# A change to a kernel

A Trainium2 kernel in raw Bass. Each change is traced through the code before it is run; then its result is given, and at the end why.

## The inputs

The reference program's inputs, by name, type and shape:

~~~text
L0_attn_data: float32 [8, 256, 512]
L0_attn_weight: float32 [512, 512]
L0_attn_mask: int32 [512, 512]
L0_ffn_W: float32 [512, 512]
L0_ffn_bias: float32 [512]
L0_ffn_A: float32 [16, 16, 512]
L0_ffn_Bf: float32 [16, 512, 16]
L0_ffn_coeffs: float32 [16]
L0_ffn_scales: float32 [16]
L1_attn_Wq_down: float32 [512, 64]
L1_attn_Wq_up: float32 [64, 512]
L1_attn_Wq_rope: float32 [512, 8192]
L1_attn_Wkv_down: float32 [512, 64]
L1_attn_Wk_up: float32 [64, 512]
L1_attn_Wv_up: float32 [64, 512]
L1_attn_Wk_rope: float32 [512, 64]
L1_attn_Wo: float32 [512, 512]
L1_ffn_w_gate_up: float32 [2752, 512]
L1_ffn_w_down: float32 [512, 1376]
~~~

## The kernel

This version passes the check below. Parts that the changes do not touch are left out, as marked.

~~~python
import concourse.bass as bass
from concourse import mybir
from contextlib import ExitStack
F32 = mybir.dt.float32
F32R = mybir.dt.float32r
I32 = mybir.dt.int32
ALU = mybir.AluOpType
ACT = mybir.ActivationFunctionType
AXX = mybir.AxisListType.X
P = 128
TOK, D = 2048, 512
NT = TOK // P
G = 4
GT = NT // G
GW = GT * P
DC = D // P
S = 256
# ... lines 18 to 20 left out
NI = -(-I_FF // P)
PW = 3 * D // 2
CW = 3 * D
L0_AT = 8 * CW
H = 128
HD, ROPE = 4, 64
# ... lines 27 to 33 left out
def split_products(nc, out, hi_w, lo_w, hi_x, lo_x, first, last):
    nc.tensor.matmul(out, hi_w, hi_x, start=first, stop=False)
    nc.tensor.matmul(out, lo_w, hi_x, start=False, stop=False)
    return nc.tensor.matmul(out, hi_w, lo_x, start=False, stop=last)
def build(nc, x, wT, mwT, maskT, a_er, b_er, coef, scal, bias, ffw, wdown, wqu, wku, wvu, wrope, wo, out):
    ctx = ExitStack()
    with ctx:
        def sem(name):
            return ctx.enter_context(nc.semaphore(name))
        def sbuf(stack, name, shape, dt):
            return stack.enter_context(nc.sbuf_tensor(name, shape, dt))
        x_mid = nc.dram_tensor("x_mid", (NT, P, D), F32).ap()
        exq = nc.dram_tensor("exq", (H, EX, TOK), F32).ap()
        exk = nc.dram_tensor("exk", (H, EX, TOK), F32).ap()
        att = nc.dram_tensor("att", (H, HD + 1, TOK), F32).ap()
        psum = ctx.enter_context(nc.psum_tensor("psum", [P, 8 * 512], F32))
        def bank(n):
            return psum[:, 512 * n:512 * n + 512]
        ident = sbuf(ctx, "ident", [P, P], F32)
        stat = sbuf(ctx, "stat", [P, GT, 6], F32)
        mv = sbuf(ctx, "mv", [P, GT, 2], F32)
        rstd = sbuf(ctx, "rstd", [P, GT], F32)
        nbias = sbuf(ctx, "nbias", [P, GT], F32)
        veps = sbuf(ctx, "veps", [P, GT], F32)
# ... lines 58 to 70 stand in the diff
        s_scal = sbuf(setup, "s_scal", [P, 2], F32)
        s_bias = sbuf(setup, "s_bias", [1, D], F32)
        s_ones = sbuf(setup, "s_ones", [1, P], F32)
        s_bd = sbuf(setup, "s_bd", [P, P], F32)
        s_cnt = sbuf(setup, "s_cnt", [P, DC * D // MB], F32)
        s_keep = sbuf(setup, "s_keep", [P, DC * D // MB], F32)
        setup.close()
        XTH = sbuf(set_a, "XTH", [P, DC, GW], F32R)
        XTL = sbuf(set_a, "XTL", [P, DC, GW], F32R)
# ... lines 80 to 106 stand in the diff
        b_wdl = sbuf(set_b, "b_wdl", [P, DC, 2 * P], F32R)
        b_x = PB[:, :, :].rearrange("p a (t d) -> p a t d", t=GT)
        b_wd = VST[:, :, :, :].rearrange("p a b c -> p (a b c)")
        b_kt = X2[:, 0, 0, :]
        b_up = (WUP[:, 0, :], WUP[:, 1, :], OSB[:, 0:2, :].rearrange("p a b -> p (a b)"))
        b_uph = tuple(X2[:, n // 2, n % 2, :] for n in (1, 2, 3))
        b_upl = tuple(X2[:, n // 2, n % 2, :] for n in (4, 5, 6))
        b_cq, b_ckv = WRH[:, 1, :], WRL[:, 1, :]
        b_eh = X1[:, 0:2, :, :].rearrange("p a b n -> p (a b) n")
        b_el = X1[:, 2:4, :, :].rearrange("p a b n -> p (a b) n")
        set_b.close()
        x_loaded = [sem(f"x_loaded{g}") for g in range(G)]
        loaded = dict((n, sem("loaded_" + n)) for n in ("updates", "bias", "mask", "wT", "mw"))
        setup_done = sem("setup_done")
        wts = dict((n, sem(n)) for n in ("w_ready", "b_ready", "cnt_ready", "cnt_sum", "keep_ready", "upd_done",
                                         "weff_done", "mw_done", "wh_done", "bias_bc", "ident0", "ident_done",
                                         "consts_done"))
        def half(W, n):
            return W[:, L0_AT + n * DC * D:L0_AT + (n + 1) * DC * D]
        with nc.Block() as block:
            @block.sync
            def _(sp):
                for dst, src, signal in ((s_coef[:, :], coef, "updates"), (s_scal[:, :], scal, "updates"),
# ... lines 130 to 132 left out
                    sp.dma_start(dst, src).then_inc(loaded[signal], 16)
# ... lines 134 to 143 left out
            def _(dve):
# ... lines 145 to 150 left out
                nc.vector.tensor_tensor(s_coef[:, :], s_coef[:, :], s_scal[:, :], ALU.mult).then_inc(wts["w_ready"], 1)
                dve.wait_ge(wts["w_ready"], 1)
                for k in range(2):
                    nc.vector.tensor_scalar(s_b[:, k, :], s_b[:, k, :], s_coef[:, k:k + 1], None,
                                            ALU.mult).then_inc(wts["b_ready"], 1)
# ... lines 156 to 184 left out
            def _(pe):
# ... lines 186 to 188 left out
                for c in range(DC):
                    for k in range(2):
                        last = nc.tensor.matmul(bank(c), s_a[:, k, P * c:P * (c + 1)], s_b[:, k, :], start=(k == 0),
# ... lines 192 to 197 left out
        NORM = ("stat_step", "waited", "var", "rstd", "stats", "normed", "transposed", "high", "low")
        FFN = ("raw_high", "raw_read", "split", "products", "residual", "gate_up", "gated", "hidden", "hidden_high",
               "hidden_low", "down", "stored")
        def dense_sems(tag, names):
            return dict((n, sem(tag + n)) for n in names)
        def tp_bank(t):
            return bank(4 + (t + 2) % 4)
        def moments(dve, s, n, srcs):
            for t in range(GT):
                nc.vector.bn_stats(stat[:, t, :], srcs[t]).then_inc(s["stat_step"], 1)
            dve.wait_ge(s["stat_step"], n * (2 * GT) + GT)
            dve.sem_inc(s["waited"], 1)
            for t in range(GT):
                nc.vector.bn_aggr(mv[:, t, :], stat[:, t, :]).then_inc(s["stat_step"], 1)
            dve.wait_ge(s["stat_step"], n * (2 * GT) + 2 * GT)
            nc.vector.tensor_scalar(veps[:, :], mv[:, :, 1], EPS, None, ALU.add).then_inc(s["var"], 1)
        def offsets(dve, s, n):
            dve.wait_ge(s["rstd"], n + 1)
            nc.vector.scalar_tensor_tensor(out=nbias[:, :], in0=mv[:, :, 0], scalar=-1.0, in1=rstd[:, :],
                                           op0=ALU.mult, op1=ALU.mult).then_inc(s["stats"], 1)
        def inverse_root(pool, s, n):
            pool.wait_ge(s["var"], n + 1)
            if n > 0:
                pool.wait_ge(s["normed"], GT * n)
            nc.gpsimd.tensor_tensor(rstd[:, :], veps[:, :], minus_half[:, :], ALU.pow).then_inc(s["rstd"], 1)
        def normalise(act, s, n, group, t, src, dst, wait_slot):
            act.wait_ge(s["stats"], group + 1)
            if wait_slot:
                act.wait_ge(s["transposed"], n - 1)
            nc.scalar.activation(dst, src, ACT.Identity, bias=nbias[:, t:t + 1],
                                 scale=rstd[:, t:t + 1]).then_inc(s["normed"], 1)
        def transpose(pe, s, n, t, src, wait_bank):
            pe.wait_ge(s["normed"], n + 1)
            if wait_bank is not None:
                pe.wait_ge(s["low"], wait_bank)
            for c in range(DC):
                last = nc.tensor.transpose(tp_bank(t)[:, P * c:P * (c + 1)], src[:, P * c:P * (c + 1)], ident[:, :])
            last.then_inc(s["transposed"], 1)
        def chunks(ap):
            return ap.rearrange("p (c n) -> p c n", c=DC)
# ... lines 238 to 243 stand in the diff
        def xt(W, t):
            return W[:, :, P * t:P * (t + 1)]
        def xtile(T):
            return X[:, bass.ds(T, 1), :].rearrange("p a d -> p (a d)")
        def linear_pe(pe, s, m, w):
            def product(t):
                pe.wait_ge(s["low"], m + (t + 1))
                if not isinstance(m, int) or m + t >= 4:
                    pe.wait_ge(s["residual"], m + (t - 3))
                for c in range(DC):
                    wh, wl = (half(W, w)[:, D * c:D * (c + 1)] for W in (WH, WL))
                    last = split_products(nc, bank(t), XTH[:, c, P * t:P * (t + 1)], XTL[:, c, P * t:P * (t + 1)], wh,
                                          wl, c == 0, c == DC - 1)
                last.then_inc(s["products"], 1)
# ... lines 258 to 268 left out
        def linear_dve(dve, s, m, n, T, T_later, bias_at):
            dve.wait_ge(s["normed"], m + GT)
            offsets(dve, s, n + 1)
            for t in range(GT):
# ... lines 273 to 275 left out
                else:
                    residual(s, t, T, 0.5, s["acc"])
                    dve.wait_ge(s["acc"], bias_at + (t + 1))
                    nc.vector.tensor_tensor(xtile(T + t), xtile(T + t), bias_half[:, :],
                                            ALU.add).then_inc(s["residual"], 1)
                if t == 2 and T_later is not None:
                    dve.wait_ge(s["residual"], m + 1)
# ... lines 283 to 286 left out
        def residual(s, t, T, factor, signal):
            nc.vector.scalar_tensor_tensor(out=xtile(T + t), in0=bank(t), scalar=factor, in1=xtile(T + t),
                                           op0=ALU.mult, op1=ALU.add).then_inc(signal, 1)
        def gate_up(pe, s, m, g, i):
# ... lines 291 to 295 left out
            for k in range(2):
                for c in range(DC):
                    a = i * CW + k * D + c * P
                    last = split_products(nc, bank(4 + 2 * (i % 2) + k), WH[:, a:a + P], WL[:, a:a + P], XTH[:, c, :],
                                          XTL[:, c, :], c == 0, c == DC - 1)
            last.then_inc(s["gate_up"], 1)
        def down(pe, s, m, g, i, wait_banks):
# ... lines 303 to 306 left out
            for t in range(GT):
                hh, hl = (W[:, i % 2, P * t:P * (t + 1)] for W in (HH, HL))
                last = split_products(nc, bank(t), hh, hl, WH[:, a:a + D], WL[:, a:a + D], i == 0, i == NI - 1)
# ... lines 310 to 344 left out
        def ffn_dve(dve, s, m, g, ln, n, T, T_next, ahead, prior):
            for i in range(NI):
# ... lines 347 to 349 left out
                nc.vector.tensor_tensor(HF[:, :], bank(5 + 2 * (i % 2)), SG[:, :], ALU.mult).then_inc(s["hidden"], 1)
                if ahead and i == 4:
                    dve.wait_ge(s["residual"], prior)
                    moments(dve, s, n, [xtile(T_next + t) for t in range(GT)])
                if ahead and i == 5:
                    dve.wait_ge(s["normed"], ln)
# ... lines 356 to 359 left out
                nc.vector.tensor_tensor(HL[:, i % 2, :], HF[:, :], HH[:, i % 2, :],
                                        ALU.subtract).then_inc(s["hidden_low"], 1)
# ... lines 362 to 370 left out
        def load_pieces(sp, s, todo, raw_in):
            for n, (src, _, width, _) in enumerate(todo):
                if n >= 2:
                    sp.wait_ge(s["raw_read"], n - 1)
                sp.dma_start(RAW[:, n % 2, 0:width], src).then_inc(raw_in[n % 2], 16)
        def split_piece(pool, s, raw_in, n, piece):
            _, a, width, chunk = piece
            raw = RAW[:, n % 2, 0:width]
            pool.wait_ge(raw_in[n % 2], 16 * (n // 2 + 1))
            nc.gpsimd.tensor_scalar(WH[:, a:a + width], raw, 1.0, 1.0, ALU.mult, ALU.mult).then_inc(s["raw_high"], 1)
            pool.wait_ge(s["raw_high"], n + 1)
            nc.gpsimd.tensor_tensor(WL[:, a:a + width], raw, WH[:, a:a + width], ALU.subtract).then_inc(s["raw_read"], 1)
            if chunk is not None:
                pool.wait_ge(s["raw_read"], n + 1)
                pool.sem_inc(s["split"], 1)
        sa = dense_sems("a_", NORM + FFN + ("acc", "consts"))
        raw_in = [sem(f"a_raw_in{n}") for n in range(2)]
        todo = [p for i in range(NI) for p in pieces(i)]
# ... lines 389 to 403 stand in the diff
                for n in range(LG):
                    inverse_root(pool, sa, n + 1)
                    if n * CW < L0_AT:
                        for k in (2 * n, 2 * n + 1):
                            split_piece(pool, sa, raw_in, k, todo[k])
                pool.wait_ge(sa["products"], FF0)
                for k in range(2 * L0_AT // CW, len(todo)):
# ... lines 411 to 416 stand in the diff
                    transpose(pe, sa, t, t, XN[:, t % 2, :], None)
                for layer, w in enumerate(LAYERS):
                    m0 = layer * NT
                    if layer == 0:
                        linear_pe(pe, sa, 0, w)
                    with pe.Fori(int(layer == 0), G) as g:
                        linear_pe(pe, sa, g * GT + m0, w)
                with pe.Fori(0, G - 1) as g:
                    ffn_pe(pe, sa, g * GT + FF0, g, g * GT + (FF0 + GT), True)
# ... lines 426 to 434 stand in the diff
                        linear_act(act, sa, g * GT + m0, g + G * layer, (g + 1) % G * GT)
                with act.Fori(0, G - 1) as g:
                    ffn_act(act, sa, g * GT + FF0, g, g * GT + (FF0 + GT), g + (LG + 1), g * GT + GT, True)
                ffn_act(act, sa, FF0 + NT - GT, G - 1, 0, 0, 0, False)
            @block.vector
            def _(dve):
                dve.wait_ge(setup_done, 3)
                dve.wait_ge(x_loaded[0], 16)
                nc.vector.memset(minus_half[:, :], -0.5).then_inc(sa["consts"], 1)
                dve.wait_ge(sa["consts"], 1)
                moments(dve, sa, 0, [X[:, t, :] for t in range(GT)])
                offsets(dve, sa, 0)
                dve.wait_ge(x_loaded[1], 16)
                moments(dve, sa, 1, [X[:, GT + t, :] for t in range(GT)])
                for t in range(GT):
                    low_half(dve, sa, t, t, xt(XTL, t), xt(XTH, t))
                for g in range(2, G):
                    dve.wait_ge(x_loaded[g], 16)
                for layer, w in enumerate(LAYERS):
                    m0, last = layer * NT, layer == len(LAYERS) - 1
                    bias_at = None if w else (layer // 2) * NT
                    with dve.Fori(0, G - int(last)) as g:
                        linear_dve(dve, sa, g * GT + m0, g + G * layer, g * GT, (g + 2) % G * GT,
                                   None if bias_at is None else g * GT + bias_at)
                    if last:
                        linear_dve(dve, sa, m0 + NT - GT, G * layer + G - 1, NT - GT, None, bias_at + NT - GT)
# ... lines 461 to 473 stand in the diff
        def all_stored(eng):
# ... lines 475 to 506 stand in the diff
                    for r, src in rows:
                        sp.wait_ge(sp1["ex_high" if src is eh else "ex_low"], NEX * g + n + 1)
                        sp.dma_start(ex[32 * c:32 * (c + 1), HD * r:HD * (r + 1), GW * g:GW * (g + 1)],
                                     src.bitcast(F32)).then_inc(ex_stored[n % NSLOT], 16)
# ... lines 511 to 544 stand in the diff
                    if k >= NSLOT:
# ... lines 546 to 633 stand in the diff
        ex_in = [sem(f"m_ex_in{n}") for n in range(G)]
        row_in = [sem(f"m_row_in{n}") for n in range(2)]
        sums_out = [sem(f"m_sums_out{n}") for n in range(G)]
        TURN = 8
        TURNS = UNITS // TURN
        ST = (psum[:, 0:1024], psum[:, 1024:2048])
        MX = (bank(4), bank(5))
        QR = bank(6)
        AUX = bank(7)
        PVO, TR = AUX[:, 0:S], AUX[0:8, S:S + P]
# ... lines 644 to 666 left out
        def sync_step(sp, i, k):
            tg, pair = k % G, i * 2 + k // G
            if active(i, k, 0):
                if tg == 0 and more_pairs(i, k):
                    sp.wait_ge(m["wr_low"], i * 2 + (k // G + 1))
                    sp.dma_start(WRAW[:, (k // G + 1) % 2, :], wrope[bass.ds(i * 2 + (k // G + 1), 1)].rearrange(
                        "a p n -> p (a n)")).then_inc(m["wraw_loaded"], 16)
                wait_unit(sp, m["scores"], i, k, 4, 2, 2)
# ... lines 675 to 706 left out
        def split_rope(pool, i, k, w, n):
            pool.wait_ge(m["wraw_loaded"], (n + 1) * 16)
            if not isinstance(i, int) or TURN * i + k > 0:
                pool.wait_ge(m["q_ps"], count(i, k, 0, 1, 0))
            pool.sem_inc(m["waited"], 1)
            nc.gpsimd.tensor_scalar(WRH[:, w, :], WRAW[:, w, :], 1.0, 1.0, ALU.mult,
                                    ALU.mult).then_inc(m["wr_high"], 1)
            pool.wait_ge(m["wr_high"], n + 1)
            nc.gpsimd.tensor_tensor(WRL[:, w, :], WRAW[:, w, :], WRH[:, w, :], ALU.subtract).then_inc(m["wr_low"], 1)
        def pe_step(pe, i, k):
            tg, w = k % G, k // G
            def maxima(j):
# ... lines 719 to 722 left out
                for q in range(2):
                    last = nc.tensor.matmul(MX[j % 2][:, S * q:S * (q + 1)],
# ... lines 725 to 727 left out
            def queries(cs):
                for c in cs:
                    a = P * c
                    last = split_products(nc, QR, WRH[:, w, a:a + P], WRL[:, w, a:a + P],
# ... lines 732 to 754 left out
            if active(i, k, 3):
# ... lines 756 to 758 left out
                for h in range(2):
                    wait_unit(pe, m["exps"], i, k, 4, 2, h + 1)
                    for b in range(2):
                        for kt in range(2):
# ... lines 763 to 767 left out
                            last = nc.tensor.matmul(o, K2[:, ks], X2[:, t3, h, qs], start=False, stop=True)
                    last.then_inc(m["scores"], 1)
            if active(i, k, 4):
# ... lines 771 to 775 left out
                for kt in range(2):
                    for j in range(4):
                        h, b = j // 2, j % 2
                        last = nc.tensor.matmul(PVO[32 * j:32 * (j + 1), :], VST[:, GT * t4 + 2 * b + kt, h, :],
# ... lines 780 to 782 left out
        def act_step(act, i, k):
# ... lines 784 to 788 left out
            if active(i, k, 0):
# ... lines 790 to 792 left out
                nc.scalar.copy(X2[ROPE:P, tg, 0, :], QR[0:ROPE, :]).then_inc(m["q_high1"], 1)
                nc.scalar.copy(X1[0:ROPE, tg, 1, :], QR[ROPE:P, :])
                nc.scalar.copy(X2[ROPE:P, tg, 1, :], QR[ROPE:P, :]).then_inc(m["q_high"], 1)
# ... lines 796 to 801 left out
        def dve_step(dve, i, k):
# ... lines 803 to 810 left out
            if active(i, k, 0):
                wait_unit(dve, m["q_high1"], i, k, 0, 1, 1)
                nc.vector.tensor_tensor(X2[0:ROPE, tg, 0, :], QR[0:ROPE, :], X1[0:ROPE, tg, 0, :], ALU.subtract)
                wait_unit(dve, m["q_high"], i, k, 0, 1, 1)
                nc.vector.tensor_tensor(X2[0:ROPE, tg, 1, :], QR[ROPE:P, :], X2[ROPE:P, tg, 1, :],
                                        ALU.subtract).then_inc(m["q_low"], 1)
            if active(i, k, 4):
                wait_unit(dve, m["pv"], i, k, 4, 1, 1)
                wait_dma(dve, sums_out, i, k, 8, 64)
                nc.vector.tensor_copy(OSB[:, k % G, :], PVO).then_inc(m["pv_out"], 1)
        with nc.Block() as block:
            @block.sync
            def _(sp):
                sp.dma_start(WRAW[:, 0, :], wrope[0]).then_inc(m["wraw_loaded"], 16)
                project_sync(sp)
                sp.wait_ge(m["ones"], 1)
                steps(sp, sync_step)
                for n in range(G):
# ... lines 829 to 835 stand in the diff
                pool.wait_ge(m["vst_init"], 1)
                nc.gpsimd.memset(VST[:, :, :, HD:HD + 1], 1.0).then_inc(m["vst_init"], 1)
                pool.wait_ge(m["vst_init"], 2)
                pool.wait_ge(sp1["v_copied"], NT)
# ... lines 840 to 846 stand in the diff
            def _(act):
                project_act(act)
                all_stored(act)
                steps(act, act_step)
            @block.tensor
            def _(pe):
# ... lines 853 to 859 stand in the diff
        craw_in = [sem(f"c_raw_in{n}") for n in range(2)]
        wo_cols = [(0, PW), (PW, 2 * PW), (2 * PW, DC * D)]
        ctodo = [(wo[:, a:b], L0_AT + a, b - a, None) for a, b in wo_cols]
        NWO = len(ctodo)
        ctodo += [p for i in range(NI) for p in pieces(i)]
        NUM = (XN[:, 0, :], XN[:, 1, :], SG[:, :])
        DEN = (bias_half[:, :], HF[:, :])
        o = dict((n, sem("o_" + n)) for n in ("zeros", "spread", "recip", "factor", "quotient"))
        num_in = [sem(f"o_num_in{n}") for n in range(3)]
        den_in = [sem(f"o_den_in{n}") for n in range(2)]
        def ot(W, Z, g):
            return Z[:, :, :] if g % 2 == 0 else half(W, 1).rearrange("p (c n) -> p c n", c=DC)
        with nc.Block() as block:
            @block.sync
            def _(sp):
                load_pieces(sp, sc, ctodo, craw_in)
                for g in range(G):
                    sp.wait_ge(sc["residual"], NT + GT * (g + 1))
                    sp.dma_start(out[GT * g:GT * (g + 1)].rearrange("t p d -> p t d"),
                                 X[:, GT * g:GT * (g + 1), :]).then_inc(sc["stored"], 16)
                sp.wait_ge(sc["stored"], 16 * G)
            @block.gpsimd
            def _(pool):
                nc.gpsimd.memset(spread[:, :, :], 0.0).then_inc(o["zeros"], 1)
                pool.wait_ge(o["zeros"], 1)
                for c in range(DC):
                    v = spread[:, c, :].rearrange("p (h d) -> p h d", d=HD)
                    nc.gpsimd.affine_select(out=v, in_=v, compare_op=ALU.not_equal, fill=1.0, base=-c * P // HD,
                                            pattern=[[-1, P // HD], [0, HD]],
                                            channel_multiplier=1).then_inc(o["spread"], 1)
                for k, piece in enumerate(ctodo):
                    if k == NWO + 12:
                        inverse_root(pool, sc, 0)
                    if k == NWO + 2 * L0_AT // CW:
                        pool.wait_ge(sc["products"], NT)
# ... lines 895 to 898 left out
            def _(pe):
# ... lines 900 to 909 left out
                for g in range(G):
                    if g + 1 < G:
                        factors(g + 1)
                    for t in range(GT):
                        if g > 0:
                            pe.wait_ge(sc["residual"], GT * (g - 1) + t + 1)
                        for c in range(DC):
                            if t == 0:
                                pe.wait_ge(sc["low"], DC * g + c + 1)
                                if g == 0:
                                    pe.wait_ge(sc["raw_read"], -(-D * (c + 1) // PW))
                            wh, wl = (half(W, 0)[:, D * c:D * (c + 1)] for W in (WH, WL))
                            last = split_products(nc, bank(t), ot(WH, XTH, g)[:, c, P * t:P * (t + 1)],
                                                  ot(WL, XTL, g)[:, c, P * t:P * (t + 1)], wh, wl, c == 0,
                                                  c == DC - 1)
                        last.then_inc(sc["products"], 1)
# ... lines 926 to 931 left out
            def _(act):
                def load_den(g):
                    if g >= 2:
                        act.wait_ge(o["factor"], DC * (g - 1))
                    act.dma_start(DEN[g % 2], att[:, HD, GW * g:GW * (g + 1)]).then_inc(den_in[g % 2], 16)
                def load_num(n):
                    g, c = n // DC, n % DC
                    if n >= 3:
                        act.wait_ge(sc["low"], n - 2)
                    act.dma_start(NUM[n % 3], att[32 * c:32 * (c + 1), 0:HD, GW * g:GW * (g + 1)]
# ... lines 942 to 946 left out
                for g in range(G):
                    act.dma_start(X[:, GT * g:GT * (g + 1), :], x_mid[GT * g:GT * (g + 1)].rearrange("t p d -> p t d")
                                  ).then_inc(sc["loaded"], 16)
                for n in range(G * DC):
                    g, c = n // DC, n % DC
                    if c == 0 and 1 <= g < G - 1:
                        load_den(g + 1)
                    act.wait_ge(o["quotient"], n + 1)
                    if g >= 2:
                        act.wait_ge(sc["products"], GT * (g - 1))
# ... lines 957 to 965 stand in the diff
            @block.vector
            def _(dve):
                def invert(g):
                    dve.wait_ge(den_in[g % 2], 16 * (g // 2 + 1))
                    nc.vector.reciprocal(DEN[g % 2], DEN[g % 2]).then_inc(o["recip"], 1)
                def add_projection(g, t):
                    dve.wait_ge(sc["products"], GT * g + t + 1)
                    residual(sc, t, GT * g, 1.0, sc["residual"])
                def divide(n):
                    dve.wait_ge(o["factor"], n + 1)
                    dve.wait_ge(num_in[n % 3], 16 * (n // 3 + 1))
                    nc.vector.tensor_tensor(NUM[n % 3], NUM[n % 3], bank(4 + n % DC),
                                            ALU.mult).then_inc(o["quotient"], 1)
                def quotient_low(n):
                    g, c = n // DC, n % DC
                    dve.wait_ge(sc["high"], n + 1)
                    if g >= 2:
                        dve.wait_ge(sc["products"], GT * (g - 1))
                    nc.vector.tensor_tensor(ot(WL, XTL, g)[:, c, :], NUM[n % 3], ot(WH, XTH, g)[:, c, :],
                                            ALU.subtract).then_inc(sc["low"], 1)
                invert(0)
                divide(0)
                for n in range(G * DC):
# ... lines 989 to 994 left out
                    if n == DC:
                        dve.wait_ge(sc["loaded"], 16 * G)
# ... lines 997 to 1000 left out
                dve.wait_ge(sc["residual"], GT)
# ... lines 1002 to 1017 left out
    data = a["L0_attn_data"]
# ... lines 1019 to 1058 left out
~~~

## The check

Each version is built for the chip and then run in the instruction-level simulator with its race detector on. The run must end, and the outputs must be finite and agree with the reference within bounds. A version can fail by a data race, a semaphore race, a deadlock, NaN or inf, wrong values, a read of memory that it has not written, or a refusal by the build. The simulator fills memory that was never written with NaN and refuses most reads of bytes that still belong to an earlier tile. The race detector takes semaphore waits and drains, with what follows from them, as order. Queue order serves between TensorE's matmuls and transposes, except in the row-tile case below; on another engine it does not order a compute instruction's write after an earlier compute instruction's read, whatever the distance. It also counts as data races, when nothing orders them, two engines on one PSUM bank and 32-partition quadrant, reads included; two matmuls from different row tiles of one tiling mode into one bank and quadrant; and two Pool instructions in which different Q7 cores both read or both write the same 16 partitions, the cores being counted from each operand's start partition. A wait on an engine's compute instruction covers its earlier compute instructions. Most reads of SBUF or PSUM bytes last written under another tensor's name are refused, padding included.

## Change 1, to the kernel above

~~~diff
--- before.py
+++ after.py
@@ -58,13 +58,17 @@
         minus_half = sbuf(ctx, "minus_half", [P, GT], F32)
         set_a = ExitStack()
         X = sbuf(set_a, "X", [P, NT, D], F32)
+        bias_half = sbuf(set_a, "bias_half", [P, D], F32)
+        setup = ExitStack()
+        s_mask = sbuf(setup, "s_mask", [P, DC * D], I32)
+        setup.close()
+        RAW = sbuf(set_a, "RAW", [P, 2, CW // 2], F32)
+        spread = sbuf(set_a, "spread", [P, DC, P], F32)
         WH = sbuf(set_a, "WH", [P, NI * CW], F32R)
         WL = sbuf(set_a, "WL", [P, NI * CW], F32R)
-        bias_half = sbuf(set_a, "bias_half", [P, D], F32)
         setup = ExitStack()
         s_wT = sbuf(setup, "s_wT", [P, DC * D], F32)
         s_mw = sbuf(setup, "s_mw", [P, DC * D], F32)
-        s_mask = sbuf(setup, "s_mask", [P, DC * D], I32)
         s_a = sbuf(setup, "s_a", [P, 2, D], F32)
         s_b = sbuf(setup, "s_b", [P, 2, D], F32)
         s_coef = sbuf(setup, "s_coef", [P, 2], F32)
@@ -80,27 +84,25 @@
         HH = sbuf(set_a, "HH", [P, 2, GW], F32R)
         HL = sbuf(set_a, "HL", [P, 2, GW], F32R)
         XN = sbuf(set_a, "XN", [P, 2, D], F32)
-        RAW = sbuf(set_a, "RAW", [P, 2, CW // 2], F32)
-        spread = sbuf(set_a, "spread", [P, DC, P], F32)
         SG = sbuf(set_a, "SG", [P, GW], F32)
         HF = sbuf(set_a, "HF", [P, GW], F32)
         set_a.close()
         set_b = ExitStack()
+        PB = sbuf(set_b, "PB", [P, 2, 4 * 512], F32)
+        X1 = sbuf(set_b, "X1", [P, G, 2, GW], F32R)
+        VST = sbuf(set_b, "VST", [P, NT, 2, 32], F32)
+        WUP = sbuf(set_b, "WUP", [P, 2, D], F32)
+        OSB = sbuf(set_b, "OSB", [P, G, S], F32)
         XAH = sbuf(set_b, "XAH", [P, DC, TOK], F32R)
         XAL = sbuf(set_b, "XAL", [P, DC, TOK], F32R)
         K1 = sbuf(set_b, "K1", [P, 2, TOK], F32R)
         K2 = sbuf(set_b, "K2", [P, TOK], F32R)
-        X1 = sbuf(set_b, "X1", [P, G, 2, GW], F32R)
         X2 = sbuf(set_b, "X2", [P, G, 2, GW], F32R)
         WRH = sbuf(set_b, "WRH", [P, 2, DC * P], F32R)
         WRL = sbuf(set_b, "WRL", [P, 2, DC * P], F32R)
         NM = sbuf(set_b, "NM", [8, 2, P], F32R)
-        PB = sbuf(set_b, "PB", [P, 2, 4 * 512], F32)
         WRAW = sbuf(set_b, "WRAW", [P, 2, DC * P], F32)
-        VST = sbuf(set_b, "VST", [P, NT, 2, 32], F32)
         VA = sbuf(set_b, "VA", [P, NT, D], F32)
-        OSB = sbuf(set_b, "OSB", [P, G, S], F32)
-        WUP = sbuf(set_b, "WUP", [P, 2, D], F32)
         MXS = sbuf(set_b, "MXS", [P, 2, 8], F32)
         b_xn = sbuf(set_b, "b_xn", [P, 2, D], F32)
         b_wdh = sbuf(set_b, "b_wdh", [P, DC, 2 * P], F32R)
@@ -238,6 +240,12 @@
         def high_half(act, s, n, t, dst):
             act.wait_ge(s["transposed"], n + 1)
             nc.scalar.copy(dst, chunks(tp_bank(t))).then_inc(s["high"], 1)
+        def first_group(act, s):
+            normalise(act, s, 0, 0, 0, X[:, 0, :], XN[:, 0, :], False)
+            for t in range(GT):
+                if t + 1 < GT:
+                    normalise(act, s, t + 1, 0, t + 1, X[:, t + 1, :], XN[:, (t + 1) % 2, :], t + 1 >= 2)
+                high_half(act, s, t, t, xt(XTH, t))
         def low_half(dve, s, m, t, dst, high):
             dve.wait_ge(s["high"], m + 1)
             nc.vector.tensor_tensor(dst, chunks(tp_bank(t)), high, ALU.subtract).then_inc(s["low"], 1)
@@ -389,15 +397,25 @@
         LAYERS = (0, 1, 0)
         FF0 = len(LAYERS) * NT
         LG = len(LAYERS) * G
+        sb = dense_sems("b_", NORM)
+        sp1 = dict((n, sem("p_" + n)) for n in (
+            "w_loaded", "wd_high", "wd_low", "up_high", "up_low", "c_ps", "k_ps", "c_high", "c_low", "k_high", "k_low",
+            "k_again", "ex_ps", "ex_high", "ex_low", "v_copied"))
+        x_in = [sem(f"x_in{n}") for n in range(2)]
+        ex_stored = [sem(f"ex_stored{n}") for n in range(4)]
         with nc.Block() as block:
             @block.sync
             def _(sp):
                 load_pieces(sp, sa, todo, raw_in)
+                sp.wait_ge(sa["raw_read"], len(todo))
+                sp.wait_ge(sa["residual"], FF0)
+                for dst, src in [(b_wd, wdown)] + [(b_up[n][r:r + ROPE, :], w) for n, w in enumerate((wqu, wku, wvu))
+                                                   for r in (0, ROPE)]:
+                    sp.dma_start(dst, src).then_inc(sp1["w_loaded"], 16)
                 for g in range(G):
                     sp.wait_ge(sa["residual"], FF0 + GT * (g + 1))
                     sp.dma_start(x_mid[GT * g:GT * (g + 1)].rearrange("t p d -> p t d"),
                                  X[:, GT * g:GT * (g + 1), :]).then_inc(sa["stored"], 16)
-                sp.wait_ge(sa["stored"], 16 * G)
             @block.gpsimd
             def _(pool):
                 inverse_root(pool, sa, 0)
@@ -411,6 +429,8 @@
                     split_piece(pool, sa, raw_in, k, todo[k])
                 for n in range(LG + 1, LG + G):
                     inverse_root(pool, sa, n)
+                pool.wait_ge(sa["normed"], FF0 + NT)
+                inverse_root(pool, sb, 0)
             @block.tensor
             def _(pe):
                 for t in range(GT):
@@ -426,9 +446,7 @@
                 ffn_pe(pe, sa, FF0 + NT - GT, G - 1, 0, False)
             @block.scalar
             def _(act):
-                for t in range(GT):
-                    normalise(act, sa, t, 0, t, X[:, t, :], XN[:, t % 2, :], t >= 2)
-                    high_half(act, sa, t, t, xt(XTH, t))
+                first_group(act, sa)
                 for layer, w in enumerate(LAYERS):
                     m0 = layer * NT
                     with act.Fori(0, G) as g:
@@ -461,13 +479,11 @@
                 with dve.Fori(0, G - 1) as g:
                     ffn_dve(dve, sa, g * GT + FF0, g, g * GT + (FF0 + GT), g + (LG + 1), g * GT, g * GT + GT, True,
                             g * GT + (FF0 + 2 * GT - NT))
+                dve.wait_ge(sa["residual"], FF0 + GT)
+                moments(dve, sb, 0, [X[:, t, :] for t in range(GT)])
+                dve.wait_ge(sa["normed"], FF0 + NT)
+                offsets(dve, sb, 0)
                 ffn_dve(dve, sa, FF0 + NT - GT, G - 1, 0, 0, NT - GT, 0, False, 0)
-        sb = dense_sems("b_", NORM)
-        sp1 = dict((n, sem("p_" + n)) for n in (
-            "w_loaded", "wd_high", "wd_low", "up_high", "up_low", "c_ps", "k_ps", "c_high", "c_low", "k_high", "k_low",
-            "k_again", "ex_ps", "ex_high", "ex_low", "v_copied"))
-        x_in = [sem(f"x_in{n}") for n in range(2)]
-        ex_stored = [sem(f"ex_stored{n}") for n in range(4)]
         NEX = 2 * DC
         NOUT = NEX + GT
         NSLOT = 4
@@ -475,32 +491,31 @@
             for n in range(NSLOT):
                 eng.wait_ge(ex_stored[n], 16 * 3 * NEX * G // NSLOT)
         def ex_bank(n):
-            return bank((2 + n) % 4)
-        def k_again(pool, g):
-            at = slice(GW * g, GW * (g + 1))
-            pool.wait_ge(sp1["k_high"], g + 1)
-            nc.gpsimd.tensor_scalar(K1[0:ROPE, 1, at], K1[0:ROPE, 0, at], 1.0, 1.0, ALU.mult,
-                                    ALU.mult).then_inc(sp1["k_again"], 1)
+            return bank(n % 4)
+        C_PS, K_PS = bank(6), bank(7)
+        def tile_bank(n):
+            return 2 + n % 2
         def project_pool(pool):
+            pool.wait_ge(sp1["w_loaded"], 16 * 7)
+            for n in range(3):
+                nc.gpsimd.tensor_scalar(b_uph[n], b_up[n], 1.0, 1.0, ALU.mult, ALU.mult).then_inc(sp1["up_high"], 1)
+            inverse_root(pool, sb, 1)
+            split_rope(pool, 0, 0, 0, 0)
+            nc.gpsimd.memset(K1[ROPE:96, :, :].bitcast(F32), 1.0).then_inc(m["ones"], 1)
             for g in range(G):
-                inverse_root(pool, sb, g)
-                if g > 0:
-                    k_again(pool, g - 1)
-            k_again(pool, G - 1)
+                if g + 2 < G:
+                    inverse_root(pool, sb, g + 2)
+                at = slice(GW * g, GW * (g + 1))
+                pool.wait_ge(sp1["k_high"], g + 1)
+                nc.gpsimd.tensor_scalar(K1[0:ROPE, 1, at], K1[0:ROPE, 0, at], 1.0, 1.0, ALU.mult,
+                                        ALU.mult).then_inc(sp1["k_again"], 1)
         def project_sync(sp):
-            def load_x(g):
-                if g >= 2:
-                    sp.wait_ge(sb["normed"], GT * (g - 1))
+            sp.wait_ge(sa["stored"], 16 * G)
+            for g in range(2, G):
+                sp.wait_ge(sb["normed"], GT * (g - 1))
                 sp.dma_start(b_x[:, g % 2, :, :], x_mid[GT * g:GT * (g + 1)].rearrange("t p d -> p t d")
                              ).then_inc(x_in[g % 2], 16)
-            load_x(0)
-            for dst, src in [(b_wd, wdown)] + [(b_up[n][r:r + ROPE, :], w) for n, w in enumerate((wqu, wku, wvu))
-                                               for r in (0, ROPE)]:
-                sp.dma_start(dst, src).then_inc(sp1["w_loaded"], 16)
-            load_x(1)
             for g in range(G):
-                if g + 2 < G:
-                    load_x(g + 2)
                 for n in range(NEX):
                     c, eh, el = n % DC, b_eh[:, n % NSLOT, :], b_el[:, n % NSLOT, :]
                     ex, rows = (exq, ((0, eh), (1, eh), (2, el))) if n < DC else (exk, ((0, eh), (2, eh), (1, el)))
@@ -511,34 +526,47 @@
             all_stored(sp)
         def project_dve(dve):
             def x_moments(g):
-                dve.wait_ge(x_in[g % 2], 16 * (g // 2 + 1))
+                if g >= 2:
+                    dve.wait_ge(x_in[g % 2], 16)
                 moments(dve, sb, g, [b_x[:, g % 2, t, :] for t in range(GT)])
+            def x_offsets(g):
+                dve.wait_ge(sb["normed"], GT * g)
+                offsets(dve, sb, g)
             def x_low(n):
-                low_half(dve, sb, n, n % GT, XAL[:, :, P * n:P * (n + 1)], XAH[:, :, P * n:P * (n + 1)])
-            x_moments(0)
-            offsets(dve, sb, 0)
+                low_half(dve, sb, n, tile_bank(n), XAL[:, :, P * n:P * (n + 1)], XAH[:, :, P * n:P * (n + 1)])
+            def cq_low(g):
+                dve.wait_ge(sp1["c_high"], 2 * g + 1)
+                nc.vector.tensor_tensor(b_cq[ROPE:P, :], C_PS[0:ROPE, :], b_cq[0:ROPE, :],
+                                        ALU.subtract).then_inc(sp1["c_low"], 1)
+            def ckv_low(g):
+                dve.wait_ge(sp1["c_high"], 2 * g + 2)
+                nc.vector.tensor_tensor(b_ckv[0:ROPE, :], C_PS[ROPE:P, :], b_ckv[ROPE:P, :],
+                                        ALU.subtract).then_inc(sp1["c_low"], 1)
+            def k_low(g):
+                dve.wait_ge(sp1["k_high"], g + 1)
+                nc.vector.tensor_tensor(K2[ROPE:P, GW * g:GW * (g + 1)], K_PS[ROPE:P, :], b_kt[ROPE:P, :],
+                                        ALU.subtract).then_inc(sp1["k_low"], 1)
+            x_moments(1)
             dve.wait_ge(sp1["wd_high"], 1)
             nc.vector.tensor_tensor(b_wdl[:, :, :], b_wd.rearrange("p (c n) -> p c n", c=DC), b_wdh[:, :, :],
                                     ALU.subtract).then_inc(sp1["wd_low"], 1)
+            for n in range(GT):
+                x_low(n)
+            x_offsets(1)
             for n in range(3):
                 dve.wait_ge(sp1["up_high"], n + 1)
                 nc.vector.tensor_tensor(b_upl[n], b_up[n], b_uph[n], ALU.subtract).then_inc(sp1["up_low"], 1)
-            x_moments(1)
-            for n in range(GT):
-                x_low(n)
+            x_low(GT)
+            cq_low(0)
+            x_low(GT + 1)
+            ckv_low(0)
+            x_low(GT + 2)
+            x_low(GT + 3)
+            k_low(0)
+            x_moments(2)
+            x_offsets(2)
             for g in range(G):
-                dve.wait_ge(sp1["c_high"], 2 * g + 1)
-                nc.vector.tensor_tensor(b_cq[ROPE:P, :], bank(0)[0:ROPE, :], b_cq[0:ROPE, :],
-                                        ALU.subtract).then_inc(sp1["c_low"], 1)
-                dve.wait_ge(sp1["c_high"], 2 * g + 2)
-                nc.vector.tensor_tensor(b_ckv[0:ROPE, :], bank(0)[ROPE:P, :], b_ckv[ROPE:P, :],
-                                        ALU.subtract).then_inc(sp1["c_low"], 1)
-                dve.wait_ge(sp1["k_high"], g + 1)
-                nc.vector.tensor_tensor(K2[ROPE:P, GW * g:GW * (g + 1)], bank(1)[ROPE:P, :], b_kt[ROPE:P, :],
-                                        ALU.subtract).then_inc(sp1["k_low"], 1)
-                if g + 1 < G:
-                    dve.wait_ge(sb["normed"], GT * (g + 1))
-                    offsets(dve, sb, g + 1)
+                n2 = GT * (g + 2)
                 for n in range(NEX):
                     k = NEX * g + n
                     dve.wait_ge(sp1["ex_high"], k + 1)
@@ -546,88 +574,145 @@
                         dve.wait_ge(ex_stored[n % NSLOT], 48 * (k // NSLOT))
                     nc.vector.tensor_tensor(b_el[:, n % NSLOT, :], ex_bank(n), b_eh[:, n % NSLOT, :],
                                             ALU.subtract).then_inc(sp1["ex_low"], 1)
-                    if n % 2 and g + 1 < G:
-                        x_low(GT * (g + 1) + n // 2)
+                    if n % 2 == 0 and n > 0 and g + 2 < G:
+                        x_low(n2 + n // 2 - 1)
                 if g + 2 < G:
-                    x_moments(g + 2)
+                    x_low(n2 + GT - 1)
+                if g + 3 < G:
+                    x_moments(g + 3)
+                if g + 1 < G:
+                    cq_low(g + 1)
+                    if g + 3 < G:
+                        x_offsets(g + 3)
+                    ckv_low(g + 1)
+                    k_low(g + 1)
         def project_act(act):
             def x_normalise(n):
                 normalise(act, sb, n, n // GT, n % GT, b_x[:, n // GT % 2, n % GT, :], b_xn[:, n % 2, :], n >= 2)
             def x_high(n):
-                high_half(act, sb, n, n % GT, XAH[:, :, P * n:P * (n + 1)])
-            act.wait_ge(sp1["w_loaded"], 16 * 7)
-            nc.scalar.copy(b_wdh[:, :, :], b_wd.rearrange("p (c n) -> p c n", c=DC)).then_inc(sp1["wd_high"], 1)
-            for n in range(GT):
-                x_normalise(n)
-                x_high(n)
-            for n in range(3):
-                nc.scalar.copy(b_uph[n], b_up[n]).then_inc(sp1["up_high"], 1)
-            for g in range(G):
-                at = slice(GW * g, GW * (g + 1))
+                high_half(act, sb, n, tile_bank(n), XAH[:, :, P * n:P * (n + 1)])
+            def cq_high(g):
                 act.wait_ge(sp1["c_ps"], g + 1)
                 if g > 0:
+                    act.wait_ge(sp1["ex_ps"], NOUT * (g - 1) + DC)
+                nc.scalar.copy(b_cq[0:ROPE, :], C_PS[0:ROPE, :]).then_inc(sp1["c_high"], 1)
+            def ckv_high(g):
+                if g > 0:
                     act.wait_ge(sp1["ex_ps"], NOUT * g)
-                nc.scalar.copy(b_cq[0:ROPE, :], bank(0)[0:ROPE, :]).then_inc(sp1["c_high"], 1)
-                nc.scalar.copy(b_ckv[ROPE:P, :], bank(0)[ROPE:P, :]).then_inc(sp1["c_high"], 1)
+                nc.scalar.copy(b_ckv[ROPE:P, :], C_PS[ROPE:P, :]).then_inc(sp1["c_high"], 1)
+            def k_high(g):
+                at = slice(GW * g, GW * (g + 1))
                 act.wait_ge(sp1["k_ps"], g + 1)
                 if g > 0:
                     act.wait_ge(sp1["k_low"], g)
-                nc.scalar.copy(b_kt[ROPE:P, :], bank(1)[ROPE:P, :])
-                nc.scalar.copy(K2[0:ROPE, at], bank(1)[0:ROPE, :])
-                nc.scalar.copy(K1[0:ROPE, 0, at], bank(1)[0:ROPE, :]).then_inc(sp1["k_high"], 1)
+                nc.scalar.copy(b_kt[ROPE:P, :], K_PS[ROPE:P, :])
+                nc.scalar.copy(K2[0:ROPE, at], K_PS[0:ROPE, :])
+                nc.scalar.copy(K1[0:ROPE, 0, at], K_PS[0:ROPE, :]).then_inc(sp1["k_high"], 1)
+            x_normalise(0)
+            x_normalise(1)
+            act.wait_ge(sp1["w_loaded"], 16 * 7)
+            nc.scalar.copy(b_wdh[:, :, :], b_wd.rearrange("p (c n) -> p c n", c=DC)).then_inc(sp1["wd_high"], 1)
+            x_high(0)
+            x_normalise(2)
+            x_high(1)
+            x_normalise(3)
+            x_high(2)
+            x_high(3)
+            x_normalise(GT)
+            x_normalise(GT + 1)
+            x_high(GT)
+            x_normalise(GT + 2)
+            cq_high(0)
+            x_high(GT + 1)
+            ckv_high(0)
+            x_normalise(GT + 3)
+            x_high(GT + 2)
+            x_high(GT + 3)
+            k_high(0)
+            act.wait_ge(sa["stored"], 16 * G)
+            for g in range(G):
+                n2 = GT * (g + 2)
+                if g + 2 < G:
+                    x_normalise(n2)
                 for n in range(NEX):
                     k = NEX * g + n
                     act.wait_ge(sp1["ex_ps"], NOUT * g + n + 1)
                     if k >= NSLOT:
                         act.wait_ge(ex_stored[n % NSLOT], 48 * (k // NSLOT))
                     nc.scalar.copy(b_eh[:, n % NSLOT, :], ex_bank(n)).then_inc(sp1["ex_high"], 1)
-                    if g + 1 < G:
-                        if n % 2:
-                            x_high(GT * (g + 1) + n // 2)
-                        else:
-                            x_normalise(GT * (g + 1) + n // 2)
+                    if g + 2 < G:
+                        if n % 2 and n + 1 < NEX:
+                            x_normalise(n2 + (n + 1) // 2)
+                        elif n % 2 == 0 and n > 0:
+                            x_high(n2 + n // 2 - 1)
+                if g + 2 < G:
+                    x_high(n2 + GT - 1)
+                if g + 1 < G:
+                    cq_high(g + 1)
                 for t in range(GT):
                     act.wait_ge(sp1["ex_ps"], NOUT * g + NEX + t + 1)
                     nc.scalar.copy(VA[:, GT * g + t, :], ex_bank(NEX + t)).then_inc(sp1["v_copied"], 1)
+                if g + 1 < G:
+                    ckv_high(g + 1)
+                    k_high(g + 1)
         def project_pe(pe):
             def x_transpose(n):
-                transpose(pe, sb, n, n % GT, b_xn[:, n % 2, :], n - 3 if n >= GT else None)
-            for n in range(GT):
-                x_transpose(n)
-            for g in range(G):
-                at = slice(GW * g, GW * (g + 1))
+                transpose(pe, sb, n, tile_bank(n), b_xn[:, n % 2, :], n - 1 if n >= 2 else None)
+            def project_down(g, k, ps, signal):
+                for c in range(DC):
+                    at = slice(GW * g, GW * (g + 1))
+                    last = split_products(nc, ps, b_wdh[:, c, P * k:P * (k + 1)], b_wdl[:, c, P * k:P * (k + 1)],
+                                          XAH[:, c, at], XAL[:, c, at], c == 0, c == DC - 1)
+                last.then_inc(signal, 1)
+            def c_down(g):
                 pe.wait_ge(sb["low"], GT * (g + 1))
                 pe.wait_ge(sp1["wd_low"], 1)
                 if g > 0:
-                    pe.wait_ge(sp1["v_copied"], GT * g)
-                for k, signal in ((0, "c_ps"), (1, "k_ps")):
-                    for c in range(DC):
-                        last = split_products(nc, bank(k), b_wdh[:, c, P * k:P * (k + 1)],
-                                              b_wdl[:, c, P * k:P * (k + 1)], XAH[:, c, at], XAL[:, c, at],
-                                              c == 0, c == DC - 1)
-                    last.then_inc(sp1[signal], 1)
-                pe.wait_ge(sp1["up_low"], 3)
-                for n in range(NOUT):
-                    if n == 0:
-                        pe.wait_ge(sp1["c_low"], 2 * g + 1)
-                    if n == 2:
-                        pe.wait_ge(sp1["c_low"], 2 * g + 2)
-                        pe.wait_ge(sp1["k_low"], g + 1)
-                    if n >= NSLOT:
-                        pe.wait_ge(sp1["ex_low"], NEX * g + n - NSLOT + 1)
-                    elif g > 0 and n < 2:
-                        pe.wait_ge(sp1["v_copied"], GT * (g - 1) + n + 1)
-                    part, c = n // DC, n % DC
-                    both = b_ckv if part else b_cq
-                    for up in (b_uph, b_upl):
-                        if part < 2:
-                            w, r = up[part][:, P * c:P * (c + 1)], both
-                        else:
-                            w, r = both[:, P * c:P * (c + 1)], up[part]
-                        last = nc.tensor.matmul(ex_bank(n), w, r, start=up is b_uph, stop=up is b_upl)
-                    last.then_inc(sp1["ex_ps"], 1)
-                    if n % 2 and n < NEX and g + 1 < G:
-                        x_transpose(GT * (g + 1) + n // 2)
+                    pe.wait_ge(sp1["c_low"], 2 * g)
+                project_down(g, 0, C_PS, sp1["c_ps"])
+            def k_down(g):
+                if g > 0:
+                    pe.wait_ge(sp1["k_low"], g)
+                project_down(g, 1, K_PS, sp1["k_ps"])
+            def up(g, n):
+                part, c = n // DC, n % DC
+                if c == 0 and part < 2:
+                    pe.wait_ge(sp1["c_low"], 2 * g + part + 1)
+                if n >= NSLOT:
+                    pe.wait_ge(sp1["ex_low"], NEX * g + n - NSLOT + 1)
+                elif g > 0:
+                    pe.wait_ge(sp1["v_copied"], GT * (g - 1) + n + 1)
+                both = b_ckv if part else b_cq
+                for up_w in (b_uph, b_upl):
+                    if part < 2:
+                        w, r = up_w[part][:, P * c:P * (c + 1)], both
+                    else:
+                        w, r = both[:, P * c:P * (c + 1)], up_w[part]
+                    last = nc.tensor.matmul(ex_bank(n), w, r, start=up_w is b_uph, stop=up_w is b_upl)
+                last.then_inc(sp1["ex_ps"], 1)
+            for n in range(GT):
+                x_transpose(n)
+            c_down(0)
+            x_transpose(GT)
+            x_transpose(GT + 1)
+            k_down(0)
+            x_transpose(GT + 2)
+            x_transpose(GT + 3)
+            pe.wait_ge(sp1["up_low"], 3)
+            for g in range(G):
+                n2 = GT * (g + 2)
+                for n in range(NEX):
+                    up(g, n)
+                    if n % 2 == 0 and n > 0 and g + 2 < G:
+                        x_transpose(n2 + n // 2 - 1)
+                if g + 2 < G:
+                    x_transpose(n2 + GT - 1)
+                if g + 1 < G:
+                    c_down(g + 1)
+                for n in range(NEX, NOUT):
+                    up(g, n)
+                if g + 1 < G:
+                    k_down(g + 1)
         m = dict((n, sem("m_" + n)) for n in (
             "ones", "vst_init", "wraw_loaded", "wr_high", "wr_low", "q_ps", "q_high1", "q_high", "q_low", "mx_ps", "maxed", "max_t",
             "neg_max", "waited", "scores", "exps", "vst", "pv", "pv_out"))
@@ -829,7 +914,6 @@
                     sp.wait_ge(sums_out[n], 64 * UNITS // G)
             @block.gpsimd
             def _(pool):
-                split_rope(pool, 0, 0, 0, 0)
                 project_pool(pool)
                 pool.wait_ge(sp1["wd_low"], 1)
                 nc.gpsimd.memset(VST[:, :, :, :], 0.0).then_inc(m["vst_init"], 1)
@@ -840,7 +924,6 @@
                 steps(pool, pool_step)
             @block.vector
             def _(dve):
-                nc.vector.memset(K1[ROPE:96, :, :].bitcast(F32), 1.0).then_inc(m["ones"], 1)
                 project_dve(dve)
                 steps(dve, dve_step)
             @block.scalar
@@ -853,7 +936,7 @@
                 project_pe(pe)
                 pe.wait_ge(sp1["v_copied"], NT)
                 pe.wait_ge(sp1["ex_low"], NEX * G)
-                pe.wait_ge(sb["low"], NT)
+                pe.wait_ge(sp1["k_low"], G)
                 pe.wait_ge(sp1["k_again"], G)
                 steps(pe, pe_step)
         sc = dense_sems("c_", NORM + FFN + ("loaded",))
@@ -957,9 +1040,7 @@
                     nc.scalar.copy(ot(WH, XTH, g)[:, c, :], NUM[n % 3]).then_inc(sc["high"], 1)
                     if 1 <= n and n + 2 < G * DC:
                         load_num(n + 2)
-                for t in range(GT):
-                    normalise(act, sc, t, 0, t, X[:, t, :], XN[:, t % 2, :], t >= 2)
-                    high_half(act, sc, t, t, xt(XTH, t))
+                first_group(act, sc)
                 with act.Fori(0, G - 1) as g:
                     ffn_act(act, sc, g * GT + NT, g, g * GT + GT, g + 1, g * GT + GT, True)
                 ffn_act(act, sc, 2 * NT - GT, G - 1, 0, 0, 0, False)
~~~

### Trace

1. The diff, hunk by hunk.
- Hunk 1: set_a order becomes X, bias_half, RAW, spread, WH, WL; `s_mask` is opened and closed alone, so RAW and spread lie over it.
- Hunk 2: set_b order becomes PB, X1, VST, WUP, OSB, XAH, XAL, K1, K2, X2, and so on.
- Hunk 3: new `first_group`, normalise one tile ahead.
- Hunk 4: `sb`, `sp1`, `x_in`, `ex_stored` are declared earlier; block A's sync queue loads `b_wd` and `b_up`; the wait on `sa["stored"]` leaves block A.
- Hunks 5 to 7: Pool, ACT and DVE of block A; statistics of group 0 for `sb` are computed from `X[:, t, :]`.
- Hunks 8 to 10: projection rewritten; `ex_bank(n)` is `n % 4`, `C_PS`, `K_PS` are banks 6, 7; `load_x(0)` and `load_x(1)` are removed.
- Last hunks: `split_rope` and the K1 memset move into `project_pool`; PE waits on `k_low`; `first_group(act, sc)`.

2. Layout, bytes per partition from the common base. Set_a: X is 16*512*4 = 32768; bias_half 32768 to 34816; RAW 2*768*4 = 6144, to 40960; spread 2048, to 43008; WH from 43008. Set_b: PB 2*2048*4 = 16384; X1 16384 to 32768; VST 16*2*32*4 = 4096, to 36864; WUP 4096, to 40960; OSB 4096, to 45056. `s_mask` is 8192 bytes, 34816 to 43008, exactly RAW plus spread. So PB lies over X tiles 0 to 7, and X1 over tiles 8 to 15. The same tensors are allocated in both sets, so the totals do not grow.

3. Early weight loads. `b_wd` (VST) covers bias_half and the first 2048 bytes of RAW; `b_up[0]`, `b_up[1]` (WUP) the rest of RAW; `b_up[2]` is `OSB[:, 0:2, :]`, 40960 to 43008, over spread. Are RAW and bias_half still read? `sp.wait_ge(sa["raw_read"], len(todo))` follows the last `split_piece` read, and `sp.wait_ge(sa["residual"], FF0)` follows the last bias add, which itself increments `residual`. Spread is only used in the last block. WH starts at 43008 and is untouched. No race here.

4. `s_mask` under RAW: the setup block ends before `load_pieces` writes RAW. The reads of `s_mask` are in left-out lines.

5. `first_group(act, sa)`: normalise(0), normalise(1), high(0), normalise(2) waits `transposed >= 1`, which frees XN slot 0; normalise(3) waits `transposed >= 2`, freeing slot 1. PE's transpose t waits `normed >= t+1`. The counts of `normed` and `high` are unchanged at 4 each; there is no cycle.

6. Statistics for `sb` in block A. DVE waits `sa["residual"] >= FF0 + GT` = 52, so tiles 0 to 3 are final, then runs `moments(dve, sb, 0, ...)`, incrementing `sb["var"]` to 1. Pool waits `sa["normed"] >= 64`, then `inverse_root(pool, sb, 0)` overwrites rstd after ACT's last read. `offsets(dve, sb, 0)` follows the same wait before writing nbias. Can `normed` reach 64 before the last `ffn_dve`? The last group's normalisation comes from the `ahead` trip g = 2 (`dve.wait_ge(s["normed"], ln)` with ln = 8 + 52 = 60, then presumably its offsets); those lines are left out, so this stays open without a printed fault.

7. Who writes `b_x` for groups 0 and 1? `b_x = PB[:, :, :].rearrange(...)`. The new `project_sync` loads only `for g in range(2, G)`. The old `load_x(0)` and `load_x(1)` are gone, and no printed line writes PB earlier under that name. By step 2, `b_x[:, 0]` aliases X tiles 0 to 3 and `b_x[:, 1]` tiles 4 to 7, which hold the right values on the chip, but they were last written through `xtile(T + t)`, under the name X.

8. First reads of those bytes in block B. ACT begins `project_act` with `x_normalise(0)`: `act.wait_ge(s["stats"], 1)` was met in block A, and the activation reads `b_x[:, 0, 0, :]`. DVE begins `project_dve` with `x_moments(1)`: no wait since g < 2, then `bn_stats` reads `b_x[:, 1, t, :]`. Both read PB bytes last written under X. The check refuses most reads of bytes last written under another tensor's name. The first DMA into `b_x` waits `sb["normed"] >= GT * (g - 1)` = 4, which needs ACT's reads of `b_x[:, 0]` first, so no schedule puts a PB write ahead of those. This is a refused read on every schedule.

9. Could something earlier fail? The `x_mid` stores are no longer waited for in block A; they read X, and the first block-B accesses to those bytes are reads. Writes over X: the `b_x` loads follow `sp.wait_ge(sa["stored"], 16 * G)`; `b_eh` follows `act.wait_ge(sa["stored"], 16 * G)`; `b_el` follows `ex_high`. `sa["stored"]` is waited only at its full 64. `w_loaded` is waited at the full 112. These close.

10. New operands. `nc.gpsimd.tensor_scalar(b_uph[n], b_up[n], ...)` is SBUF to SBUF into float32r, the form of `split_piece`; legal for Pool. The memset on `K1[ROPE:96]` starts at partition 64, 32 partitions, SBUF. The later Pool write `K1[0:ROPE, 1, at]` counts cores from its own start partition and writes partitions 0 to 63, disjoint from 64 to 95. `b_up` is read under the names WUP and OSB, as written in step 3.

11. PSUM. `tile_bank(n)` gives t = 2 or 3, so `tp_bank` is 4 + 0 or 4 + 1: banks 4 and 5. Transpose n waits `low >= n - 1`, the reader of tile n - 2. In `cq_low(0)` DVE reads `C_PS[0:64]` while `ckv_high(0)` reads `C_PS[64:128]`: different quadrants, which the Trainium skill, page "PSUM — Partial Sum Buffer", reports as clean. `c_down(g+1)` waits `c_low >= 2(g+1)`; `k_down` waits `k_low >= g`. `up(0, n)` for n = 4 to 11 waits `ex_low >= n - 3`; `up(1, 0)` waits `v_copied >= 1`. Each bank reuse is covered.

12. Remaining suspects, all later than step 8. `x_moments(1)` overwrites mv after block A's `offsets`, across the block end. `x_moments(2)` waits `x_in[0] >= 16`, the single load; `x_moments(3)` waits `x_in[1] >= 16`. The load of group 2 waits `normed >= 4`; group 3 waits `normed >= 8`, and DVE's read of slot 1 precedes through `stats`. `x_moments(2)` writes veps after `x_offsets(1)` waited `rstd >= 2`. No further fault appears.

13. Weighing. The build has nothing visible to refuse, and block A shows no printed race, with step 6 resting partly on left-out lines. The first instructions of ACT and DVE in block B read `PB` bytes last written as `X`, certain on every schedule. The forecast is a refused read of memory that still holds another tensor's data.

Verdict before the run: it reads memory that it has not written, or goes out of bounds (chance of passing: 7 in 100).

### Result

The version read memory that it had not written, or went out of bounds.

~~~text
RuntimeError: Attempt to read data for sbuf tensor PB (id: 38) accessed memory that's potentially conflicting with
  - X (line 44, 
~~~

## Trying a fix

Steps 7 and 8 found this fault. The message names tensor `PB` (id 38), the one read, against `X` (allocated at line 44), and is cut there. Groups 0 and 1 must be read as `X`, since a reload would undo the change; both readers need it.

~~~diff
--- before.py
+++ after.py
@@ -496,4 +496,6 @@
         def tile_bank(n):
             return 2 + n % 2
+        def x_tile(g, t):
+            return X[:, GT * g + t, :] if g < 2 else b_x[:, g % 2, t, :]
         def project_pool(pool):
             pool.wait_ge(sp1["w_loaded"], 16 * 7)
@@ -529,5 +531,5 @@
                 if g >= 2:
                     dve.wait_ge(x_in[g % 2], 16)
-                moments(dve, sb, g, [b_x[:, g % 2, t, :] for t in range(GT)])
+                moments(dve, sb, g, [x_tile(g, t) for t in range(GT)])
             def x_offsets(g):
                 dve.wait_ge(sb["normed"], GT * g)
@@ -589,5 +591,5 @@
         def project_act(act):
             def x_normalise(n):
-                normalise(act, sb, n, n // GT, n % GT, b_x[:, n // GT % 2, n % GT, :], b_xn[:, n % 2, :], n >= 2)
+                normalise(act, sb, n, n // GT, n % GT, x_tile(n // GT, n % GT), b_xn[:, n % 2, :], n >= 2)
             def x_high(n):
                 high_half(act, sb, n, tile_bank(n), XAH[:, :, P * n:P * (n + 1)])
~~~

Both readers now name `X` for tiles 0 to 7, at the same bytes. Groups 2 and 3 are loaded into `b_x` only after `normed` reaches 4 and 8; the count 8 also follows the DVE moments through `stats`. No count or space total changes. The risk is a second fault that the refusal hid, in the reordered projection or in left-out lines, but the printed bank and slot waits close, so a pass is likely. Chance of passing: 82 in 100.

The patched version failed with a data race.

~~~text
RaceCondition: Serialization hazard (Pool instruction with Q7 core 4 writing SBUF partitions 64-79 then Pool instruction with Q7 core 0 writing SBUF partitions 64-79): the earlier instruction is Pool instruction #75 and engine Pool is only synchronized with Pool instructions through #74 when the current instruction issues; two Q7 cores both reading, or both writing, the same 16 SBUF partitions at the same time can corrupt data and hang the Pool engine (seen on trn2 hardware). Make the Pool engine wait for the earlier instruction's completion before it issues the current one.
Earlier instruction:
I-3772 :  PL TensorTensor wait:S[m_wr_high]>=1 out=[dt.float32r@WRL_set:[[1024, 128], [1, 512]]] in=[dt.float32@WRAW_set:[[1024, 128], [1, 512]], dt.float32r@WRH_set:[[1024, 128], [1, 512]]] op=AluOpType.subtract  update:S[m_wr_low]++1
Current instruction:
[cut]
~~~

### A second try, on top of the first

The first fault is gone: the refused read of `PB` no longer shows, and a Pool race that it hid now does. The earlier instruction is the subtraction in `split_rope(0)`, which writes all 128 partitions of `WRL`, core 4 taking 64-79. The current one is cut, but the next Pool instruction in `project_pool` is the change's memset of `K1[ROPE:96]`; its operand starts at partition 64, so core 0 writes 64-79. Nothing waits for instruction #75. Step 10 compared the memset only with the later K1 write. The same slip follows it: `inverse_root(pool, sb, 2)` writes `rstd` from partition 0, with cores 4 and 5 on 64-95, and does not wait for the memset. This repair puts completion waits on both sides: `wr_low` before, `ones` after.

~~~diff
--- before.py
+++ after.py
@@ -504,5 +504,7 @@
             inverse_root(pool, sb, 1)
             split_rope(pool, 0, 0, 0, 0)
+            pool.wait_ge(m["wr_low"], 1)
             nc.gpsimd.memset(K1[ROPE:96, :, :].bitcast(F32), 1.0).then_inc(m["ones"], 1)
+            pool.wait_ge(m["ones"], 1)
             for g in range(G):
                 if g + 2 < G:
~~~

`wr_low` reaches 1 from the subtraction itself and `ones` reaches 1 from the memset, so neither wait needs another engine and no deadlock can arise. Later increments of `wr_low` come after this wait in Pool's order. The other printed Pool operands start at partition 0, so their cores agree. No memory is added. What remains is a fault in the later projection or the attention steps that this race hid, partly in left-out lines; a pass is likely. Chance of passing: 84 in 100.

The patched version passed the check.

The run confirms the two patches together, in the simulator (not run on a chip). Reading `X` changes the name, not the bytes; the two waits cure the Pool hazard and give up the memset's overlap with its Pool neighbours. No run tested `pool.wait_ge(m["ones"], 1)` alone. "Nothing waits for instruction #75" is false: `sync_step` waits `wr_low`; Pool did not, before the memset. The printed code shows no further place to mend.

## Why change 1 failed

Most reads of bytes last written under another tensor's name are refused, these among them; the rule is the check's own. In the passing kernel `load_x(0)` and `load_x(1)` wrote `b_x` as PB before any read. By the printed allocation order both names address the same bytes, which hold the final tiles, so only the checker objects to this first fault (not run on a chip).

The second rule holds on trn2 by the printed message ("seen on trn2 hardware"); the Trainium skill, page "GPSIMD Engine Reference", says that consecutive Pool instructions are no barrier between Q7 cores. Two cores may meet on 16 partitions when operands start differently, and if both read or both write there, a completion wait or an explicit drain must then separate the instructions. Before the change the memset of `K1[ROPE:96]` ran on DVE, outside this rule.

The trace in hindsight. Steps 7 and 8 decided the first failure, resting on step 2's overlap. The run that passed settles the left-out lines of steps 4 and 6 in the simulator.

Step 9, "first block-B accesses to those bytes are reads": true for tiles 0 to 7 only; tiles 8 to 11 are first written through `b_eh`, and tiles 12 to 15 through `b_el`.

Step 12, "No further fault appears", is false: the first try's run showed the Pool race. Step 10 skipped the memset's two direct neighbours, the `WRL` subtraction and `inverse_root(pool, sb, 2)`. The latter's waits on `var` and `normed` do not follow from the memset.

To carry over. When a change drops a load and relies on one phase's tensor lying over another's, find the name under which each first-read byte was last written; under this check most reads have to go through that same tensor, unless the bytes are first written again under the new name. When it also moves an instruction to Pool, compare the start partitions and ranges of its operands with those of every Pool instruction, before or after it, that no completion wait separates from it; the two direct neighbours are only the first to look at.
